# A change to a kernel

A Trainium2 kernel in raw Bass. Each change is traced through the code before it is run; then its result is given, and at the end why.

## The inputs

The reference program's inputs, by name, type and shape:

~~~text
L0_attn_hidden_states: float32 [2, 1024, 512]
L0_attn_qkv_w: float32 [12288, 512]
L0_attn_out_w: float32 [512, 4096]
L0_attn_gate_w: float32 [4096, 512]
L0_attn_norm_w: float32 [4096]
L0_ffn_gate_t: int32 [1792, 512]
L0_ffn_up_t: int32 [1792, 512]
L0_ffn_down_t: int32 [512, 1792]
L0_ffn_gate_s: float32 [1792]
L0_ffn_up_s: float32 [1792]
L0_ffn_down_s: float32 [512]
~~~

## The kernel

This version passes the check below. Parts that the changes do not touch are left out, as marked.

~~~python
from contextlib import ExitStack
import concourse.bass as bass
from concourse import mybir
from concourse.alu_op_type import AluOpType as ALU
P = 128
BATCH, SEQ, HID = 2, 1024, 512
TOK = BATCH * SEQ
HEADS, HD = 32, 128
FF = 1792
LN_EPS = 1e-5
RMS_EPS = 1e-5
SEG = 512
NSEG = TOK // SEG
HALVES = SEQ // SEG
CH = SEG // P
BT = SEQ // P
# ... lines 17 to 21 left out
KK, QQ, VV, GG = range(4)
# ... lines 23 to 31 left out
OUT11, OUT22, OUT12, OUT21 = range(4)
OUT_AT = {OUT11: (0, 0), OUT22: (1, 1), OUT12: (0, 1), OUT21: (1, 0)}
FG = FF // (2 * P)
FSTEPS = FG * NSEG
# ... lines 36 to 73 left out
def wait(eng, sem, value):
    if isinstance(value, int) and value <= 0:
        return
    eng.wait_ge(sem, value)
def sandwich_kernel(nc, x, w_attn, w_out, norm_w, tables, w_ints, ffn_scales, down_s, out):
    ctx = ExitStack()
    with ctx:
        def sem(name):
            return ctx.enter_context(nc.semaphore(name))
        def sb(name, shape, dt=F32, scope=ctx):
            return scope.enter_context(nc.sbuf_tensor(name, shape, dt))
        y = sb("y", [P, BT, HID])
        ident = sb("ident", [P, P])
# ... lines 87 to 112 left out
        proj = [bank(f"proj{b}") for b in range(4)]
        sc = [bank("sc0"), bank("sc1")]
        yp = [bank("yp0"), bank("yp1")]
# ... lines 116 to 119 left out
        normed, xt_done = sem("normed"), sem("xt_done")
# ... lines 121 to 124 left out
        piece_in = [sem("piece_in0"), sem("piece_in1")]
        piece_step, piece_sd_ready = sem("piece_step"), sem("piece_sd_ready")
        piece_normed, piece_turned, piece_kept = sem("piece_normed"), sem("piece_turned"), sem("piece_kept")
        piece_mixed, piece_hi_done, piece_lo_done = sem("piece_mixed"), sem("piece_hi_done"), sem("piece_lo_done")
        piece_hi_out, piece_lo_out = sem("piece_hi_out"), sem("piece_lo_out")
# ... lines 130 to 171 left out
        hid_done, hhi_done, hlo_done = sem("hid_done"), sem("hhi_done"), sem("hlo_done")
        down_done, y2acc_done = sem("down_done"), sem("y2acc_done")
        final_done, y2_scaled = sem("final_done"), sem("y2_scaled")
        last_done, out_sent = sem("last_done"), sem("out_sent")
# ... lines 176 to 199 left out
        piece = sb("piece", [P, 2 * NB * P], scope=two)
# ... lines 201 to 203 left out
        tiles = piece[:, 0:2 * HID].rearrange("p (t n) -> p t n", t=2)
# ... lines 205 to 220 left out
        h_hi = [sb(f"h_hi{j}", [P, 2, SEG], F32R, three) for j in range(2)]
        h_lo = [sb(f"h_lo{j}", [P, 2, SEG], F32R, three) for j in range(2)]
        draw = sb("draw", [P, 2, HID], I32, three)
        d_hi = sb("d_hi", [P, 2, HID], F32R, three)
        d_lo = sb("d_lo", [P, 2, HID], F32R, three)
# ... lines 226 to 235 left out
        y2_last = sb("y2_last", [P, BT, HID], scope=three)
        ds = sb("ds", [P, HID], scope=three)
        three.close()
        x_t = [x_t0, x_t1]
# ... lines 240 to 245 stand in the diff
        attn_first = nc.dram_tensor("attn_first", (BT, P, HID), F32).ap()
        mid_first = nc.dram_tensor("mid_first", (BT, P, HID), F32).ap()
# ... lines 248 to 257 left out
        def chunk(c):
            return slice(c * P, (c + 1) * P)
# ... lines 260 to 277 left out
        norm_c = [2 * HALVES + NSEG + s for s in range(NSEG)]
        def normed_count(number, t):
            return CH * number + t + 1
        @block.sync
        def _(sp):
# ... lines 283 to 317 left out
            def activations(b, i):
                sp.wait_ge(proj_done, products_until(PAIRS - 1, GG, i))
                sp.wait_ge(piece_hi_out, 16 * 2 * CH)
                sp.wait_ge(piece_lo_out, 16 * 2 * CH)
# ... lines 322 to 414 left out
            sp.dma_start(ds[:, :], down_s.partition_broadcast(P)).then_inc(ds_in, 16)
# ... lines 416 to 428 left out
            for s in range(2):
                sp.wait_ge(final_done, CH * (s + 1))
                sp.dma_start(out_tiles[s], y_first[:, tiles_of(s)]).then_inc(out_sent, 16)
            for t in range(CH):
# ... lines 433 to 439 stand in the diff
        def _(pool):
            def combine_weights(w, kind):
# ... lines 442 to 445 left out
                pool.tensor_tensor(ws[:, 0], raw[:, slot, A_21], raw[:, slot, A_22],
                                   ALU.add).then_inc(s_step, 1)
# ... lines 448 to 471 left out
            def query_decay(n, s, h):
# ... lines 473 to 477 left out
                pool.tensor_tensor(qd[:, s, h].rearrange("p (c n) -> p c n", c=CH),
                                   q[:, h, half(s)].rearrange("p (c n) -> p c n", c=CH),
                                   decay.unsqueeze(1).to_broadcast([P, CH, P]),
                                   ALU.mult).then_inc(qd_done, 1)
            def add_squares(a, s, h, first=False):
# ... lines 483 to 488 left out
                pool.tensor_tensor(total, total, sq[:, h], ALU.add).then_inc(ss_done, 1)
# ... lines 490 to 493 left out
            def add_tile(i):
                pool.wait_ge(tile_y_in, 16 * (i + 1))
                pool.wait_ge(tile_x_in, 16 * (i + 1))
                pool.tensor_tensor(tile_a[:, :], tile_a[:, :], tile_b[:, :], ALU.add).then_inc(tile_added, 1)
            def window(w, first=False, next_weights=True, rms_of=None, tile=None, part=None):
# ... lines 499 to 510 left out
                query_decay(w, 0, 0)
# ... lines 512 to 524 stand in the diff
                if tile is not None:
                    add_tile(tile)
# ... lines 527 to 537 left out
            def split_piece(j):
                pool.wait_ge(piece_hi_done, j + 1)
                pool.tensor_tensor(piece_lo.bitcast(F32R), piece_lo, piece_hi.bitcast(F32),
                                   ALU.subtract).then_inc(piece_lo_done, 1)
# ... lines 542 to 560 left out
            def add_residual(s):
                pool.wait_ge(xres_in[s], 16)
                for t in range(CH):
                    pool.wait_ge(normed, normed_count(norm_a[s], t))
                    at = (s % 2) * CH + t
                    pool.tensor_tensor(y[:, at], y[:, at], xres_last[:, at], ALU.add).then_inc(mid_added, 1)
# ... lines 567 to 570 left out
            def down_split_lo(n):
                pool.wait_ge(dhi_done, n + 1)
                pool.tensor_tensor(d_lo[:, :, :], draw[:, :, :].bitcast(F32),
                                   d_hi[:, :, :].bitcast(F32), ALU.subtract).then_inc(dlo_done, 1)
            def hidden_lo(m, par, t):
                pool.wait_ge(hhi_done, 2 * m + t + 1)
                pool.tensor_tensor(h_lo[par][:, t], hid[:, t], h_hi[par][:, t].bitcast(F32),
                                   ALU.subtract).then_inc(hlo_done, 1)
            def hidden(m, par, split=None, down=None):
                for t in range(2):
                    if down is not None and t == 1:
                        down_split_lo(down)
                    hidden_lo(m, par, t)
                    if split is not None:
                        ffn_split_lo(split, t)
            def last_residual(s):
                for t in range(CH):
                    at = (s % 2) * CH + t
                    tile = mid[s // 2][:, at]
                    pool.wait_ge(normed, normed_count(norm_c[s], t))
                    pool.tensor_tensor(tile, tile, y2[s // 2][:, at], ALU.add).then_inc(final_done, 1)
            pool.memset(ident[:, :], 0.0).then_inc(const_done, 1)
# ... lines 593 to 639 left out
            def ffn_step(m):
                n = m // 2
                if m % 2 == 0:
                    hidden(m, 0)
                else:
                    hidden(m, 1, split=n + 1 if n + 1 < ROUNDS else None, down=n)
            for m in range(3, 22):
                ffn_step(m)
# ... lines 648 to 654 left out
                if m == 21:
                    last_residual(1)
# ... lines 657 to 669 stand in the diff
                act.wait_ge(var_ready, number + 1)
                act.activation(stdev[:, number % 4], var_eps[:, number % 4],
                               ACT.Sqrt).then_inc(sd_ready, 1)
            def normalise(src, dst, number, tiles=range(CH)):
                act.wait_ge(scale_ready, number + 1)
                for t in tiles:
                    act.activation(dst(t), src(t), ACT.Identity,
                                   bias=shift[:, number % 4, t:t + 1],
                                   scale=rstd[:, number % 4, t:t + 1]).then_inc(normed, 1)
            def y_tile(s):
                return lambda t: y[:, (s % 2) * CH + t]
            ring = sc + yp
            def plain_hi(t):
                act.wait_ge(xt_done, t + 1)
                act.activation(xb[:, B_11:B_21 + 1:B_21 - B_11, 0, :, chunk(t)],
# ... lines 685 to 711 left out
            def split_hi_s(w, kind):
                act.wait_ge(s_step, 4 * kinds_until(w, kind))
                mate_product(w, kind, 3)
                act.activation(w_hi[kind % 2][:, S_1:S_4 + 1], ws[:, :, :, :],
                               ACT.Copy).then_inc(whi_s_done, 1)
# ... lines 717 to 720 left out
            def keep_s1(w, kind):
# ... lines 722 to 735 left out
            def activate(w, kind, out_block):
                n = kinds_until(w, kind)
                dst = projected(kind, out_block)
                if out_block == OUT11:
                    act.wait_ge(proj_done, products_until(w, kind, 2))
                    src = blocks_view(kind, chain(kind, 0)[:, :])
                else:
                    act.wait_ge({OUT22: c22_done, OUT12: c12_done, OUT21: c21_done}[out_block], n)
                    src = dst
                if kind == GG:
                    act.activation(dst, src, ACT.Sigmoid).then_inc(gate_done, 1)
                else:
                    act.activation(dst, src, ACT.Silu).then_inc(silu_done, 1)
# ... lines 749 to 756 left out
            def square(a, s, h):
                act.wait_ge(attn_done, att_until(a, s, h))
                wait(act, ss_done, att_until(a, s, h) - 2)
                act.activation(sq[:, h], sc[h][:, :], ACT.Square).then_inc(sq_done, 1)
            def gated_hi(a, s, h):
                act.wait_ge(gated_done, att_until(a, s, h))
                wait(act, yproj_done, BT * a + CH * s)
                act.activation(g_hi[:, h], g[:, h, half(s)], ACT.Copy).then_inc(ghi_done, 1)
            def look_at_ints(c):
                act.wait_ge(max_done, c + 1)
                act.wait_ge(piece_hi_out, 16 * 2 * CH)
                act.dma_start(check[:, :], w_blocks[c]).then_inc(check_in, 16)
            def save_first(s):
                act.wait_ge(normed, normed_count(norm_a[s], CH - 1))
                act.dma_start(attn_first[s * CH:(s + 1) * CH].rearrange("t p h -> p t h"),
                              y[:, tiles_of(s)]).then_inc(attn_out[s], 16)
# ... lines 773 to 792 left out
            def tile_hi(i):
                act.wait_ge(tile_turned, i + 1)
                act.activation(tile_b[:, :].bitcast(F32R), yp[0][:, :], ACT.Copy).then_inc(tile_hi_done, 1)
            def store_tile(i):
# ... lines 797 to 799 left out
                act.wait_ge(tile_lo_done, i + 1)
                act.dma_start(x_t_first[i, :, 1].rearrange("p h n -> p (h n)"),
                              tile_a[:, :]).then_inc(tile_lo_out, 16)
            def load_piece(j, u):
                wait(act, piece_hi_out, 16 * j)
                for s in range(HALVES):
                    act.dma_start(tiles[:, s], x_pairs[u, HALVES + s]).then_inc(piece_in[s], 16)
            def piece_root(j):
                act.wait_ge(piece_step, 7 * j + 5)
                act.activation(tile_stdev[:, :], tile_var[:, :], ACT.Sqrt).then_inc(piece_sd_ready, 1)
            def normalise_piece(j):
                act.wait_ge(piece_step, 7 * j + 7)
                for s in range(HALVES):
                    act.activation(tiles[:, s], tiles[:, s], ACT.Identity, bias=tile_shift[:, s:s + 1],
                                   scale=tile_rstd[:, s:s + 1]).then_inc(piece_normed, 1)
            def keep_piece(j):
                act.wait_ge(piece_turned, j + 1)
                wait(act, piece_lo_out, 16 * j)
                for m in range(2):
                    act.activation(mix[:, B_21 * m:B_21 * m + T_3 + 1:T_3],
                                   yp[0][:, 2 * P * m:2 * P * (m + 1)].rearrange("p (s n) -> p s n", s=HALVES),
                                   ACT.Copy).then_inc(piece_kept, 1)
            def piece_high(j):
                act.wait_ge(piece_mixed, 4 * (j + 1))
                act.activation(piece_hi, piece_lo,
                               ACT.Copy).then_inc(piece_hi_done, 1)
            def store_high(j):
                act.wait_ge(piece_hi_done, j + 1)
                act.dma_start(piece_blocks[0, j],
                              piece_hi.bitcast(F32).rearrange("p (b n) -> p b n", b=NB)).then_inc(piece_hi_out, 16)
            def store_low(j):
                act.wait_ge(piece_lo_done, j + 1)
                act.dma_start(piece_blocks[1, j], mix[:, :, :]).then_inc(piece_lo_out, 16)
# ... lines 833 to 840 left out
            def window(w, next_weights=True, checks=None, first_done=False, finish=None, begin=None,
                       part=None, next_part=None, into_ffn=False):
# ... lines 843 to 845 left out
                keep_s1(w, KK)
                if first_done:
                    square_root(norm_a[0])
# ... lines 849 to 865 stand in the diff
                activate(w, KK, OUT12)
# ... lines 867 to 876 stand in the diff
                    for s in range(HALVES):
                        normalise(y_tile(s), y_tile(s), norm_a[s])
                        save_first(s)
                activate(w, QQ, OUT11)
                keep_s1(w, VV)
# ... lines 882 to 892 stand in the diff
                split_hi_a(w, GG)
                activate(w, QQ, OUT21)
                square(a, 1, 0)
# ... lines 896 to 910 stand in the diff
                    act.wait_ge(wlo_a_done, kinds_until(w, GG))
                    act.dma_start(fraw[:, :, :, :, :], w_ffn[0]).then_inc(fraw_in, 16)
                keep_s1(w, GG)
                activate(w, VV, OUT22)
                if next_weights:
                    split_hi_s(w + 1, KK)
                activate(w, VV, OUT12)
# ... lines 918 to 923 stand in the diff
                if begin is not None:
                    keep_mid(begin)
                if into_ffn:
                    ffn_split_hi(0, 0, None)
# ... lines 928 to 933 stand in the diff
                if next_weights:
                    split_hi_a(w + 1, QQ)
                activate(w, GG, OUT21)
            def first_window():
                keep_s1(0, KK)
                keep_s1(0, QQ)
                block_hi(T_3)
                block_hi(T_1)
                activate(0, KK, OUT11)
                block_hi(B_22)
                block_hi(T_4)
                activate(0, KK, OUT22)
                split_hi_s(0, VV)
                split_hi_a(0, VV)
                activate(0, KK, OUT12)
                activate(0, KK, OUT21)
# ... lines 950 to 1020 left out
            def down_convert(n):
                act.wait_ge(draw_in, 16 * (n + 1))
                act.activation(draw[:, :, :].bitcast(F32), draw[:, :, :], ACT.Copy)\
                    .then_inc(dcv_done, 1)
            def down_split_hi(n, d):
                act.wait_ge(dcv_done, n + 1)
                wait(act, down_done, 4 * d)
                act.activation(d_hi[:, :, :], draw[:, :, :].bitcast(F32), ACT.Copy)\
                    .then_inc(dhi_done, 1)
            def ffn_silu(m, t):
                act.wait_ge(fproj_done, 4 * m + 2 * t + 1)
                wait(act, hlo_done, 2 * m + t - 1)
                act.activation(hid[:, t], ffn_ps[2 * t][:, :], ACT.Silu,
                               scale=fs[:, t:t + 1]).then_inc(fsilu_done, 1)
            def hidden_hi(m, par, t):
# ... lines 1036 to 1045 stand in the diff
                if down is not None:
                    down_convert(down)
                for t in range(2):
                    if down is not None and t == 1:
                        down_split_hi(down, m - 1)
                    ffn_silu(m, t)
                    if split is not None:
                        ffn_split_hi(split, t, m)
                    hidden_hi(m, par, t)
# ... lines 1055 to 1058 left out
            def numbered_step(m, turn=None):
                n = m // 2
                following = n + 1 if n + 1 < ROUNDS else None
                if m % 2 == 0:
                    ffn_step(m, 0, scales=n, convert=following, turn=turn)
                else:
                    ffn_step(m, 1, split=following, down=n, turn=turn)
# ... lines 1066 to 1103 left out
            numbered_step(9)
            numbered_step(10, turn=2)
            normalise_b(3)
            numbered_step(11)
            numbered_step(12, turn=3)
            for m in range(13, 18):
                numbered_step(m)
            square_root(norm_c[0])
            numbered_step(18)
            final_norm(0)
            numbered_step(19)
            numbered_step(20)
            square_root(norm_c[1])
            numbered_step(21)
            final_norm(1)
            with act.Fori(FG + 4, ROUNDS - 1) as n:
# ... lines 1120 to 1129 stand in the diff
            def tile_statistics(src, number, t):
                dve.bn_stats(stats[:, number % 4, t], src(t)).then_inc(ln_own, 1)
                own[0] += 1
            def norm_variances(number, extra=None):
# ... lines 1134 to 1139 left out
                if extra is None:
                    dve.tensor_scalar(var_eps[:, z], meanvar[:, z, :, 1], LN_EPS, None,
                                      ALU.add).then_inc(var_ready, 1)
                else:
                    dve.tensor_tensor(var_eps[:, z], meanvar[:, z, :, 1], extra,
                                      ALU.add).then_inc(var_ready, 1)
# ... lines 1146 to 1149 left out
            def norm_scales(number):
# ... lines 1151 to 1155 left out
                dve.scalar_tensor_tensor(shift[:, z], meanvar[:, z, :, 0], -1.0, rstd[:, z],
                                         ALU.mult, ALU.mult).then_inc(scale_ready, 1)
# ... lines 1158 to 1187 left out
            def scale_out_weights(a):
                dve.wait_ge(ow_in, 16 * (a + 1))
                dve.wait_ge(norm_in, 16 * (a + 1))
                for h in range(2):
                    dve.tensor_scalar(ow[:, h], ow[:, h], nw[:, h:h + 1], None,
                                      ALU.mult).then_inc(ow_scaled, 1)
            def keep_s2(w, kind):
                dve.wait_ge(proj_done, products_until(w, kind, 6))
                dve.wait_ge(s1_done, kinds_until(w, kind))
                dve.tensor_tensor(projected(kind, OUT21), blocks_view(kind, chain(kind, 1)[:, :]),
                                  projected(kind, OUT12), ALU.add).then_inc(s2_done, 1)
            def keep_s3(w, kind):
                dve.wait_ge(proj_done, products_until(w, kind, 5))
                dve.tensor_tensor(projected(kind, OUT22), blocks_view(kind, chain(kind, 1)[:, :]),
                                  projected(kind, OUT12), ALU.add).then_inc(s3_done, 1)
            def finish_22(w, kind):
# ... lines 1204 to 1206 left out
                dve.tensor_tensor(c22, blocks_view(kind, chain(kind, 2)[:, :]), c22,
                                  ALU.add).then_inc(c22_done, 1)
            def finish_12(w, kind):
                dve.wait_ge(proj_done, products_until(w, kind, 3))
                c12 = projected(kind, OUT12)
                dve.tensor_tensor(c12, blocks_view(kind, chain(kind, 1)[:, :]), c12,
                                  ALU.add).then_inc(c12_done, 1)
            def finish_21(w, kind):
# ... lines 1215 to 1217 left out
                dve.tensor_tensor(c21, blocks_view(kind, chain(kind, 2)[:, :]), c21,
                                  ALU.add).then_inc(c21_done, 1)
# ... lines 1220 to 1228 left out
            def turn_v(n, s, h):
                if h == 0:
                    dve.wait_ge(v_in, 16 * QUADS * (2 * n + 1 + s))
                wait(dve, attn_done, att_until(n - 1, s, 1))
                dve.transpose(v[:, s, :, h].rearrange("p c (i d) -> p c i d", i=QUADS),
                              v_tok[:, :, h].rearrange("p i c t -> p c i t")).then_inc(v_done, 1)
            def decay_scores(n, s, h):
# ... lines 1236 to 1241 left out
                dve.tensor_tensor(pd[:, s, h], sc[h][:, :].rearrange("p (c n) -> p c n", c=CH),
                                  mask.unsqueeze(1).to_broadcast([P, CH, P]),
                                  ALU.mult).then_inc(pdec_done, 1)
            def keep_b(n):
                dve.tensor_copy(b_prev[:, :], table[:, TAB_B:TAB_B + 2]).then_inc(b_kept, 1)
            def update_state(a, s, h):
# ... lines 1248 to 1251 left out
                for c in range(CH - s):
# ... lines 1253 to 1257 left out
                    dve.scalar_tensor_tensor(state[:, h, c], state[:, h, (c - 1) % CH],
                                             b_prev[:, h:h + 1], new,
                                             ALU.mult, ALU.add).then_inc(state_done, 1)
            def gate(a, s, h):
# ... lines 1262 to 1264 left out
                dve.tensor_tensor(at, sc[h][:, :], at, ALU.mult).then_inc(gated_done, 1)
            def add_out(a, t, first=False):
                dve.wait_ge(yproj_done, BT * a + t + 1)
                if first:
                    dve.tensor_copy(y[:, t], yp[t % 2][:, :]).then_inc(yacc_done, 1)
                else:
                    dve.tensor_tensor(y[:, t], yp[t % 2][:, :], y[:, t], ALU.add).then_inc(yacc_done, 1)
# ... lines 1272 to 1279 left out
            def rms(b, psum):
                dve.wait_ge(ssum_done, b + 1)
                dve.tensor_scalar(rms_term[:, b * BT:(b + 1) * BT], psum[:, 0:BT],
                                  LN_EPS / (HEADS * HD), LN_EPS * RMS_EPS,
                                  ALU.mult, ALU.add).then_inc(rms_ready, 1)
# ... lines 1285 to 1292 left out
            def statistics_of(i, n):
# ... lines 1294 to 1299 left out
                dve.tensor_scalar(tile_var[:, 0:1], tile_meanvar[:, 0, 1:2], LN_EPS, None,
                                  ALU.add).then_inc(tile_step, 1)
            def scales_of(i):
# ... lines 1303 to 1305 left out
                dve.scalar_tensor_tensor(tile_shift[:, 0:1], tile_meanvar[:, 0, 0:1], -1.0, tile_rstd[:, 0:1],
                                         ALU.mult, ALU.mult).then_inc(tile_step, 1)
            def tile_lo(i):
                dve.wait_ge(tile_hi_done, i + 1)
                dve.wait_ge(tile_mid_out, 16 * (i + 1))
                dve.tensor_tensor(tile_a[:, :].bitcast(F32R), yp[0][:, :], tile_b[:, :],
                                  ALU.subtract).then_inc(tile_lo_done, 1)
            def statistics_of_piece(j, n):
                for s in range(HALVES):
# ... lines 1315 to 1324 stand in the diff
                dve.wait_ge(piece_sd_ready, j + 1)
                dve.reciprocal(tile_rstd[:, :], tile_stdev[:, :]).then_inc(piece_step, 1)
                dve.wait_ge(piece_step, 7 * j + 6)
                dve.scalar_tensor_tensor(tile_shift[:, :], tile_meanvar[:, :, 0], -1.0, tile_rstd[:, :],
                                         ALU.mult, ALU.mult).then_inc(piece_step, 1)
            def mix_piece(j):
                dve.wait_ge(piece_kept, 2 * (j + 1))
                dve.tensor_tensor(mix[:, T_1], mix[:, T_3], mix[:, B_11], ALU.subtract).then_inc(piece_mixed, 1)
                dve.wait_ge(piece_mixed, 4 * j + 1)
                dve.tensor_tensor(mix[:, T_2], mix[:, B_22], mix[:, T_1], ALU.subtract).then_inc(piece_mixed, 1)
                dve.tensor_tensor(mix[:, T_3], mix[:, B_22], mix[:, T_3], ALU.subtract).then_inc(piece_mixed, 1)
                dve.wait_ge(piece_mixed, 4 * j + 2)
                dve.tensor_tensor(mix[:, T_4], mix[:, B_21], mix[:, T_2], ALU.subtract).then_inc(piece_mixed, 1)
            def window(w, first=False, checks=None, rms_of=None, ends_first=False, finish=None, begin=None,
                       part=None, next_part=False):
                a = w - 1
                if rms_of is not None:
                    rms(rms_of, yp[0])
# ... lines 1343 to 1347 left out
                if rms_of is not None:
                    norm_scales(norm_a[0])
# ... lines 1350 to 1369 stand in the diff
                    look_at_block(checks, 0)
                update_state(a, 1, 0)
# ... lines 1372 to 1376 left out
                finish_12(w, QQ)
                if first and rms_of is not None:
# ... lines 1379 to 1384 stand in the diff
                add_out(a, 2, first)
                if checks is not None:
# ... lines 1387 to 1406 left out
                add_out(a, 5, first)
# ... lines 1408 to 1415 stand in the diff
                finish_12(w, GG)
                turn_v(w, 0, 1)
                if ends_first:
                    first_statistics((4, 5))
# ... lines 1420 to 1427 stand in the diff
                finish_22(0, KK)
# ... lines 1429 to 1447 left out
                turn_v(0, 0, 0)
                turn_v(0, 0, 1)
                decay_scores(0, 1, 0)
                keep_s3(0, GG)
                finish_22(0, GG)
# ... lines 1453 to 1460 stand in the diff
                dve.wait_ge(x_first_in[t], 16)
                tile_statistics(y_tile(0), 0, t)
# ... lines 1463 to 1518 left out
            def new_scales(n):
                wait(dve, hid_done, 4 * n)
# ... lines 1521 to 1523 left out
            def hidden(m, t):
                dve.wait_ge(fproj_done, 4 * m + 2 * t + 2)
                dve.wait_ge(fsilu_done, 2 * m + t + 1)
                dve.scalar_tensor_tensor(hid[:, t], ffn_ps[2 * t + 1][:, :], fs[:, 2 + t:3 + t],
                                         hid[:, t], ALU.mult, ALU.mult).then_inc(hid_done, 1)
            def y2_tile(seg, t):
                return y2[seg // 2][:, (seg % 2) * CH + t]
            def add_down(d, seg, t, first=False):
                dve.wait_ge(down_done, 4 * d + t + 1)
                tile = y2_tile(seg, t)
                if first:
                    dve.tensor_copy(tile, yp[t % 2][:, :]).then_inc(y2acc_done, 1)
                else:
                    dve.tensor_tensor(tile, yp[t % 2][:, :], tile, ALU.add).then_inc(y2acc_done, 1)
            def statistics_c(s, tiles):
                for t in tiles:
                    tile = y2_tile(s, t)
                    if s == 2:
                        dve.wait_ge(y2_scaled, t + 1)
                    else:
                        step = 2 * FG * (s // 2) + 2 * (FG - 1) + s % 2
                        dve.wait_ge(y2acc_done, CH * step + t + 1)
                        dve.tensor_tensor(tile, tile, ds[:, :], ALU.mult).then_inc(ln_own, 1)
                        own[0] += 1
                        dve.wait_ge(ln_own, own[0])
                    tile_statistics(lambda t: y2_tile(s, t), norm_c[s], t)
            def ffn_step(m, segs, scales=None, first=(False, False), turn=None):
                if scales is not None:
                    new_scales(scales)
                for t in range(2):
                    hidden(m, t)
                    if turn is not None:
                        mid_lo(turn, (2 * t, 2 * t + 1))
                    for u in range(2):
                        add_down(m - 2 + t, segs[t], 2 - 2 * t + u, first[t])
            def numbered_step(m, turn=None):
                ffn_step(m, [2 * (d // (2 * FG)) + d % 2 for d in (m - 2, m - 1)],
                         scales=m // 2 if m % 2 == 0 else None,
                         first=[d % (2 * FG) < 2 for d in (m - 2, m - 1)], turn=turn)
# ... lines 1563 to 1609 left out
            numbered_step(15)
            statistics_c(0, (0, 1))
            numbered_step(16)
            statistics_c(0, (2, 3))
            norm_variances(norm_c[0])
            numbered_step(17)
            statistics_c(1, (0, 1))
            numbered_step(18)
            norm_scales(norm_c[0])
            statistics_c(1, (2, 3))
            norm_variances(norm_c[1])
            for m in range(19, 22):
                numbered_step(m)
            norm_scales(norm_c[1])
            with dve.Fori(FG + 4, ROUNDS - 1) as n:
# ... lines 1625 to 1646 stand in the diff
                                  ALU.mult, ALU.add).then_inc(ln_own, 1)
                own[0] += 1
# ... lines 1649 to 1654 stand in the diff
                terms = []
                for s, m in zip(stationary, moving):
                    terms.append((s[0], m[0]))
                    if drop != "moving":
# ... lines 1659 to 1661 left out
                for n, (s, m) in enumerate(terms):
                    last = pe.matmul(psum, s, m, start=start and n == 0, stop=n == len(terms) - 1,
                                     skip_group_check=more)
                if done is not None:
                    last.then_inc(done, 1)
            def product(w, kind, i, x_wait=False):
# ... lines 1668 to 1671 left out
                if i == 6:
                    pe.wait_ge(wlo_s_done, n)
                    if kind == KK:
                        wait(pe, gate_done, gates_until(w - 1, OUT11) if not (isinstance(w, int) and w == 0) else 0)
                    else:
                        pe.wait_ge(silu_done, silus_until(w, kind - 1, OUT11))
# ... lines 1678 to 1716 left out
            def attend(a, s, h):
                pe.wait_ge(qd_done, att_until(a, s, h))
                pe.wait_ge(state_done, states_until(a, s, h))
                for c in range(CH):
                    inter = c > 0 or s > 0
                    last = pe.matmul(sc[h][:, chunk(c)], v[:, s, c, h], pd[:, s, h, c],
                                     start=True, stop=not inter)
                    if inter:
                        last = pe.matmul(sc[h][:, chunk(c)], state[:, h, (c - 1) % CH],
                                         qd[:, s, h, chunk(c)], start=False, stop=True)
                last.then_inc(attn_done, 1)
            def project_out(a, t, tile=None, downs=0, part=None):
# ... lines 1729 to 1737 left out
                if downs:
                    pe.wait_ge(y2acc_done, downs - 1 + t % 2)
# ... lines 1740 to 1751 left out
            def transpose_x(src, psum, count):
                pe.wait_ge(normed, count)
# ... lines 1754 to 1805 left out
            def turn_piece(a, i, j):
                pe.wait_ge(piece_normed, 2 * (j + 1))
                wait(pe, yacc_done, BT * a - 1)
                for m in range(2):
                    for s in range(HALVES):
                        last = pe.transpose(yp[0][:, chunk(2 * m + s)], tiles[:, s, chunk(2 * m + i)],
                                            ident[:, :])
                last.then_inc(piece_turned, 1)
            def window(w, x_wait=False, rms_of=None, tile=None, part=None):
                a = w - 1
                if rms_of is not None:
                    sums_of_squares(rms_of, yp[0])
# ... lines 1818 to 1825 left out
                product(w, KK, 3, x_wait)
                attend(a, 0, 0)
# ... lines 1828 to 1837 stand in the diff
                product(w, QQ, 5)
                product(w, VV, 1)
# ... lines 1840 to 1845 left out
                attend(a, 1, 0)
# ... lines 1847 to 1850 left out
                attend(a, 1, 1)
# ... lines 1852 to 1902 left out
            def ffn_unit(narrow, m, seg, u, new_round=None):
                t, up = u // 2, u % 2
                if new_round is not None and up == 0:
                    pe.wait_ge(fhi_done if narrow else flo_done, 2 * new_round + t + 1)
                wait(pe, hid_done, 2 * (m - 1) + t + 1)
# ... lines 1908 to 1912 left out
            def project_down(narrow, d, par, t, new_round=None, outs=None):
                if t == 0:
                    pe.wait_ge(hlo_done, 2 * d + 2)
                    if new_round is not None:
                        pe.wait_ge(dhi_done if narrow else dlo_done, new_round + 1)
                if outs is not None:
                    pe.wait_ge(yacc_done, BT * last + outs - 1 + t % 2)
                wait(pe, y2acc_done, 4 * d + t - 1)
# ... lines 1921 to 1924 left out
            def ffn(narrow):
                def units(m, t, seg):
                    for u in range(2):
                        ffn_unit(narrow, m, seg, 2 * t + u, m // 2 if m % 2 == 0 else None)
                def down(d, tiles=range(CH), outs=None):
                    for t in tiles:
                        project_down(narrow, d, d % 2, t, d // 2 if d % 2 == 0 else None, outs)
                def ffn_step(m, seg, turn=None):
                    for t in range(2):
                        units(m, t, seg)
                        if turn is not None:
                            mid_transposes(turn, (2 * t, 2 * t + 1))
                        if t == 0:
                            down(m - 2, (2, 3))
                        else:
                            down(m - 1, (0, 1))
# ... lines 1941 to 1962 left out
                down(1, (0, 1), outs=BT)
                for m in range(3, 2 * FG):
                    ffn_step(m, m % 2, {10: 2, 12: 3}.get(m))
                for m in range(2 * FG, 2 * FG + 8):
                    if m < 2 * FG + 2:
                        pe.wait_ge(xlo_done, CH * (m % 2 + 1))
                    ffn_step(m, 2 + m % 2)
                with pe.Fori(FG + 4, ROUNDS - 1) as n:
                    for j in range(2):
                        for t in range(2):
                            for u in range(2):
                                ffn_unit(narrow, 2 * n + j, 2 + j, 2 * t + u, n if j == 0 else None)
                            for u in range(2):
                                if t == 0:
                                    project_down(narrow, 2 * n + j - 2, j, 2 + u)
# ... lines 1978 to 1986 stand in the diff
                ffn(True)
# ... lines 1988 to 2034 left out
~~~

## The check

Each version is built for the chip and then run in the instruction-level simulator with its race detector on. The run must end, and the outputs must be finite and agree with the reference within bounds. A version can fail by a data race, a semaphore race, a deadlock, NaN or inf, wrong values, a read of memory that it has not written, or a refusal by the build. The simulator fills memory that was never written with NaN and refuses most reads of bytes that still belong to an earlier tile. The race detector takes semaphore waits and drains, with what follows from them, as order. Queue order serves between TensorE's matmuls and transposes, except in the row-tile case below; on another engine it does not order a compute instruction's write after an earlier compute instruction's read, whatever the distance. It also counts as data races, when nothing orders them, two engines on one PSUM bank and 32-partition quadrant, reads included; two matmuls from different row tiles of one tiling mode into one bank and quadrant; and two Pool instructions in which different Q7 cores both read or both write the same 16 partitions, the cores being counted from each operand's start partition. A wait on an engine's compute instruction covers its earlier compute instructions. Most reads of SBUF or PSUM bytes last written under another tensor's name are refused, padding included.

## Change 1, to the kernel above

~~~diff
--- before.py
+++ after.py
@@ -240,6 +240,7 @@
         mid = [y_first, y]
         y2 = [y2_first, y2_last]
         ffn_ps = proj
+        last_ps = proj[0:2] + yp
         k_blocks = nc.dram_tensor("k_blocks", (HALVES, QUADS, QUAD, QUADS, 2 * CH * QUAD), F32).ap()
         v_blocks = nc.dram_tensor("v_blocks", (HALVES, QUADS, QUAD, QUADS, 2 * CH * QUAD), F32).ap()
         x_blocks = nc.dram_tensor("x_blocks", (NB, P, 2, RT, SEG), F32).ap()
@@ -433,7 +434,10 @@
                 sp.wait_ge(final_done, 2 * CH + t + 1)
                 sp.dma_start(out_tiles[2, :, t], y[:, t]).then_inc(out_sent, 16)
             for t in range(CH):
-                sp.wait_ge(last_done, t + 1)
+                if t == 2:
+                    sp.wait_ge(final_done, 3 * CH + 1)
+                else:
+                    sp.wait_ge(last_done, min(t + 1, 3))
                 sp.dma_start(out_tiles[3, :, t], y[:, CH + t]).then_inc(out_sent, 16)
             sp.wait_ge(out_sent, 16 * (2 + 2 * CH))
         @block.gpsimd
@@ -512,13 +516,13 @@
                 split_lo_s(w, GG)
                 split_lo_a(w, GG)
                 add_squares(a, 1, 0, first)
-                if part is not None:
-                    split_piece(part)
                 if next_weights:
                     combine_weights(w + 1, KK)
                 gated_lo(a, 1, 0)
                 gated_lo(a, 1, 1)
                 query_decay(w, 0, 1)
+                if part is not None:
+                    split_piece(part)
                 add_squares(a, 1, 1)
                 query_decay(w, 1, 0)
                 query_decay(w, 1, 1)
@@ -657,13 +661,18 @@
             with pool.Fori(FG + 4, ROUNDS - 1) as n:
                 hidden(2 * n, 0)
                 hidden(2 * n + 1, 1, split=n + 1, down=n)
-            ffn_step(FSTEPS - 2)
-            ffn_step(FSTEPS - 1)
+            final = FSTEPS - 1
+            ffn_step(final - 1)
+            down_split_lo(final // 2)
+            hidden_lo(final, 1, 0)
             for t in range(CH):
                 pool.wait_ge(y2acc_done, CH * (FSTEPS - 2) + t + 1)
                 pool.tensor_tensor(y2_last[:, t], y2_last[:, t], ds[:, :],
                                    ALU.mult).then_inc(y2_scaled, 1)
+            hidden_lo(final, 1, 1)
             last_residual(2)
+            pool.wait_ge(normed, normed_count(norm_c[3], 0))
+            pool.tensor_tensor(y[:, CH + 2], y[:, CH + 2], y2_last[:, CH + 2], ALU.add).then_inc(final_done, 1)
         @block.scalar
         def _(act):
             def square_root(number):
@@ -849,17 +858,17 @@
                     square_root(norm_a[1])
                 if finish is not None:
                     tile_root(finish)
+                activate(w, KK, OUT11)
+                keep_s1(w, QQ)
                 if part is not None:
                     piece_root(part)
-                activate(w, KK, OUT11)
-                keep_s1(w, QQ)
                 split_out_hi(a)
                 if finish is not None:
                     normalise_tile(finish)
+                split_hi_s(w, VV)
+                activate(w, KK, OUT22)
                 if part is not None:
                     normalise_piece(part)
-                split_hi_s(w, VV)
-                activate(w, KK, OUT22)
                 square(a, 0, 0)
                 gated_hi(a, 0, 0)
                 split_hi_a(w, VV)
@@ -867,10 +876,10 @@
                 activate(w, KK, OUT21)
                 if finish is not None:
                     tile_hi(finish)
+                square(a, 0, 1)
+                gated_hi(a, 0, 1)
                 if part is not None:
                     keep_piece(part)
-                square(a, 0, 1)
-                gated_hi(a, 0, 1)
                 if checks is not None:
                     look_at_ints(checks + 1)
                 if first_done:
@@ -882,11 +891,7 @@
                 activate(w, QQ, OUT22)
                 if finish is not None:
                     store_tile(finish)
-                if part is not None:
-                    piece_high(part)
                 k_decay(w, 1, 0)
-                if part is not None:
-                    store_high(part)
                 k_decay(w, 1, 1)
                 split_hi_s(w, GG)
                 activate(w, QQ, OUT12)
@@ -896,15 +901,15 @@
                 k_decay(w, 0, 0)
                 k_decay(w, 0, 1)
                 square(a, 1, 1)
+                if part is not None:
+                    piece_high(part)
                 activate(w, VV, OUT11)
                 gated_hi(a, 1, 0)
                 gated_hi(a, 1, 1)
+                if part is not None:
+                    store_high(part)
                 if checks is not None:
                     look_at_ints(checks + 2)
-                if part is not None:
-                    store_low(part)
-                if next_part is not None:
-                    load_piece(w, next_part)
                 if begin is not None:
                     load_tile(begin)
                 if into_ffn:
@@ -918,6 +923,8 @@
                 if next_weights:
                     split_hi_a(w + 1, KK)
                 activate(w, VV, OUT21)
+                if next_part is not None:
+                    load_piece(w, next_part)
                 if into_ffn:
                     ffn_convert(0)
                 activate(w, GG, OUT11)
@@ -928,6 +935,8 @@
                 activate(w, GG, OUT22)
                 if into_ffn:
                     ffn_split_hi(0, 1, None)
+                if part is not None:
+                    store_low(part)
                 if next_weights:
                     split_hi_s(w + 1, QQ)
                 activate(w, GG, OUT12)
@@ -1036,10 +1045,10 @@
                 act.wait_ge(hid_done, 2 * m + t + 1)
                 wait(act, down_done, 4 * (m - 1))
                 act.activation(h_hi[par][:, t], hid[:, t], ACT.Copy).then_inc(hhi_done, 1)
-            def final_norm(s):
+            def final_norm(s, tiles=range(CH)):
                 def tile(t):
                     return y2[s // 2][:, (s % 2) * CH + t]
-                normalise(tile, tile, norm_c[s])
+                normalise(tile, tile, norm_c[s], tiles)
             def ffn_step(m, par, scales=None, convert=None, split=None, down=None, turn=None):
                 if scales is not None:
                     act.wait_ge(fs_ready, scales + 1)
@@ -1120,10 +1129,16 @@
                 ffn_step(2 * n, 0, scales=n, convert=n + 1)
                 ffn_step(2 * n + 1, 1, split=n + 1, down=n)
             numbered_step(FSTEPS - 2)
-            numbered_step(FSTEPS - 1)
+            final = FSTEPS - 1
+            down_convert(final // 2)
+            down_split_hi(final // 2, final - 1)
+            for t in range(2):
+                ffn_silu(final, t)
+                hidden_hi(final, 1, t)
             square_root(norm_c[2])
             final_norm(2)
             square_root(norm_c[3])
+            final_norm(3, (2, 3))
         @block.vector
         def _(dve):
             own = [0]
@@ -1315,10 +1330,11 @@
                     dve.wait_ge(piece_in[s], 16 * (j + 1))
                     dve.bn_stats(tile_stats[:, s], tiles[:, s]).then_inc(piece_step, 1)
                 dve.wait_ge(piece_step, 7 * j + 2)
-                keep_b(n)
+                turn_v(n, 1, 0)
                 for s in range(HALVES):
                     dve.bn_aggr(tile_meanvar[:, s], tile_stats[:, s]).then_inc(piece_step, 1)
                 dve.wait_ge(piece_step, 7 * j + 4)
+                turn_v(n, 1, 1)
                 dve.tensor_scalar(tile_var[:, :], tile_meanvar[:, :, 1], LN_EPS, None,
                                   ALU.add).then_inc(piece_step, 1)
             def scales_of_piece(j):
@@ -1350,20 +1366,18 @@
                     norm_scales(norm_a[1])
                 if finish is not None:
                     scales_of(finish)
-                if part is not None:
-                    scales_of_piece(part)
                 keep_s3(w, KK)
                 scale_out_weights(a)
                 finish_22(w, KK)
                 finish_12(w, KK)
+                if part is not None:
+                    scales_of_piece(part)
                 gate(a, 0, 0)
                 finish_21(w, KK)
                 keep_s2(w, QQ)
                 gate(a, 0, 1)
                 if finish is not None:
                     tile_lo(finish)
-                if part is not None:
-                    mix_piece(part)
                 turn_k(w, 1, 0)
                 turn_k(w, 1, 1)
                 if checks is not None:
@@ -1379,6 +1393,8 @@
                     dve.wait_ge(attn_out[0], 16)
                 add_out(a, 0, first)
                 finish_21(w, QQ)
+                if part is not None:
+                    mix_piece(part)
                 gate(a, 1, 0)
                 add_out(a, 1, first)
                 keep_s2(w, VV)
@@ -1408,8 +1424,6 @@
                 decay_scores(w, 1, 1)
                 if begin is not None:
                     statistics_of(begin, w)
-                elif next_part:
-                    statistics_of_piece(w, w)
                 else:
                     keep_b(w)
                 turn_v(w, 0, 0)
@@ -1420,8 +1434,11 @@
                 add_out(a, 6, first)
                 finish_21(w, GG)
                 add_out(a, 7, first)
-                turn_v(w, 1, 0)
-                turn_v(w, 1, 1)
+                if next_part:
+                    statistics_of_piece(w, w)
+                else:
+                    turn_v(w, 1, 0)
+                    turn_v(w, 1, 1)
             def first_window():
                 keep_s2(0, KK)
                 keep_s3(0, KK)
@@ -1453,8 +1470,7 @@
                 decay_scores(0, 1, 1)
                 finish_12(0, GG)
                 finish_21(0, GG)
-                turn_v(0, 1, 0)
-                turn_v(0, 1, 1)
+                keep_b(0)
                 statistics_of_piece(0, 0)
             dve.memset(ints_max[:, :], 0.0).then_inc(max_done, 1)
             for t in range(CH):
@@ -1625,22 +1641,35 @@
                 for j in range(2):
                     ffn_step(2 * n + j, (2 + j, 3 - j), scales=n if j == 0 else None)
             numbered_step(FSTEPS - 2)
-            numbered_step(FSTEPS - 1)
+            final = FSTEPS - 1
+            def scale_down(t):
+                dve.wait_ge(down_done, CH * final + t + 1)
+                dve.tensor_tensor(y2_tile(3, t), last_ps[t][:, :], ds[:, :], ALU.mult).then_inc(y2acc_done, 1)
+            def statistics_last(t):
+                dve.wait_ge(y2acc_done, CH * final + t + 1)
+                tile_statistics(lambda t: y2_tile(3, t), norm_c[3], t)
             for t in range(2, CH):
-                add_down(FSTEPS - 2, 2, t)
-            for t in range(2):
-                add_down(FSTEPS - 1, 3, t)
-            statistics_c(2, range(CH))
+                add_down(final - 2, 3, t)
+            hidden(final, 0)
+            for t in range(CH):
+                add_down(final - 1, 2, t)
+            statistics_c(2, (0, 1))
+            hidden(final, 1)
+            statistics_c(2, (2, 3))
             norm_variances(norm_c[2])
-            statistics_c(3, (0, 1))
+            scale_down(0)
             norm_scales(norm_c[2])
-            for t in range(2, CH):
-                add_down(FSTEPS - 1, 3, t)
-                statistics_c(3, (t,))
+            scale_down(1)
+            statistics_last(0)
+            scale_down(2)
+            statistics_last(1)
+            scale_down(3)
+            statistics_last(2)
+            statistics_last(3)
             norm_variances(norm_c[3])
             norm_scales(norm_c[3])
             dve.wait_ge(scale_ready, norm_c[3] + 1)
-            for t in range(CH):
+            for t in range(2):
                 tile = y2_tile(3, t)
                 dve.tensor_scalar(tile, tile, rstd[:, norm_c[3] % 4, t:t + 1],
                                   shift[:, norm_c[3] % 4, t:t + 1],
@@ -1649,6 +1678,9 @@
                 dve.wait_ge(ln_own, own[0])
                 dve.tensor_tensor(mid[1][:, CH + t], mid[1][:, CH + t], tile,
                                   ALU.add).then_inc(last_done, 1)
+            dve.wait_ge(normed, normed_count(norm_c[3], 1))
+            dve.tensor_tensor(mid[1][:, BT - 1], mid[1][:, BT - 1], y2_tile(3, CH - 1),
+                              ALU.add).then_inc(last_done, 1)
         @block.tensor
         def _(pe):
             def split_product(psum, stationary, moving, done=None, drop=None, start=True, more=False):
@@ -1828,10 +1860,10 @@
                 product(w, KK, 4, x_wait)
                 if tile is not None:
                     turn_tile(a, tile)
+                product(w, QQ, 6)
+                attend(a, 0, 1)
                 if part is not None:
                     turn_piece(a, part, a)
-                product(w, QQ, 6)
-                attend(a, 0, 1)
                 product(w, QQ, 7)
                 product(w, QQ, 2)
                 contributions(a, 1, 0)
@@ -1978,9 +2010,25 @@
                                 else:
                                     project_down(narrow, 2 * n + j - 1, 1 - j, u, n if j == 1 else None)
                 ffn_step(FSTEPS - 2, 2)
-                ffn_step(FSTEPS - 1, 3)
-                down(FSTEPS - 2, (2, 3))
-                down(FSTEPS - 1)
+                final = FSTEPS - 1
+                down(final - 2, (2, 3))
+                units(final, 0, 3)
+                down(final - 1)
+                units(final, 1, 3)
+                for t in range(CH):
+                    if t < 2:
+                        pe.wait_ge(hid_done, 2 * final + 1)
+                        pe.wait_ge(y2acc_done, CH * (final - 1))
+                    else:
+                        pe.wait_ge(y2acc_done, CH * (final - 1) + t + 1)
+                    pe.matmul(last_ps[t][:, :], ident[:, :], y2_last[:, CH + t], start=True, stop=False,
+                              skip_group_check=True)
+                pe.wait_ge(hlo_done, 2 * final + 2)
+                for t in range(CH):
+                    split_product(last_ps[t][:, :],
+                                  [(h_hi[1][:, f, chunk(t)], h_lo[1][:, f, chunk(t)]) for f in range(2)],
+                                  [(d_hi[:, f], d_lo[:, f]) for f in range(2)],
+                                  down_done, "moving" if narrow else None, start=False, more=True)
             with pe.If(needs_lo == 1):
                 ffn(False)
             with pe.Else():
~~~

### Trace

1. Hunks, in order.
- `last_ps = proj[0:2] + yp`: names four existing banks.
- SP tail: tile 2 of segment 3 waits on `final_done`, the others on `last_done`.
- Pool window: `split_piece` moves behind `combine_weights(w + 1, KK)`, two `gated_lo` and `query_decay(w, 0, 1)`.
- Pool tail: last step unrolled; one extra residual into `y[:, CH + 2]`.
- ACT window: `piece_root`, `normalise_piece`, `keep_piece`, `piece_high`, `store_high`, `load_piece` and `store_low` all move later. `store_low` used to stand before `load_piece` and now stands after it.
- ACT tail: last step unrolled, `final_norm(3, (2, 3))`.
- DVE: `keep_b` and `turn_v` change places around `statistics_of_piece`; `scales_of_piece` and `mix_piece` move later; tail rewritten with `scale_down`.
- PE: `turn_piece` moves after `attend(a, 0, 1)`; the last down projection accumulates in `last_ps`.

2. SP tail counts. `last_residual(0..2)` gives `final_done` 12, and the added Pool instruction gives 13 = `3 * CH + 1`. `last_done` reaches 2 from `range(2)` and 3 from the `BT - 1` tile. The waits are 1, 2, 13 on `final_done`, and `min(4, 3)` = 3. Each increment of one semaphore comes from one engine, so the counts agree.

3. Tail step numbers. FG = 7, NSEG = 4, so FSTEPS = 28 and `final` = 27, a step of segment 3. After DVE's step 26, `add_down(25, 3, 2..3)` brings `y2acc_done` to 104. Then `add_down(26, 2, t)` brings 105 to 108, and `scale_down` 109 to 112. Pool waits 104+t+1 before scaling segment 2, which agrees. `statistics_last` waits 108+t+1, which agrees.

4. Do the identity matmuls overwrite a live bank? `last_ps[0]` and `last_ps[1]` are `ffn_ps[0]` and `ffn_ps[1]`, last read by `ffn_silu(27, 0)` and `hidden(27, 0)`. PE waits `hid_done` 55, the latter's increment, which itself waited `fsilu_done`. For t = 2, 3 the wait is 107 and 108, so yp[0] and yp[1] have been read by `add_down(26, 2, 2)` and `(…, 3)`. The operands `y2_last[:, CH + t]` are complete at 104. The group opens with `start=True` over the whole bank, and the later terms use `start=False`; the four groups have four banks. The PSUM page's zero-region rule is kept.

5. Can the tail lock up? ACT `down_split_hi(13, 26)` waits `down_done` 104, which PE reaches with `down(25, (2, 3))` before any step-27 unit. PE `down(26)` waits `dhi_done`/`dlo_done` 14 and `hlo_done` 54; Pool posts the low part right after step 26. DVE `statistics_c(2, (0, 1))` waits for Pool scaling, which follows `hidden_lo(27, 1, 0)`; that needs `hhi_done` 55, ACT's t = 0 work, which needs `hidden(27, 0)`, already issued on DVE. The second `hidden_lo` follows the scaling and needs `hidden(27, 1)`. No cycle.

6. Normalising half a segment: `final_norm(3, (2, 3))` posts `normed` for tiles 2 and 3 as the first two counts of `norm_c[3]`. Pool waits count 0 and touches tile `CH + 2`; DVE waits count 1 and touches `BT - 1`. The tiles match.

7. Piece chain in the window. `piece_root` waits `piece_step` 7j+5, and DVE's `scales_of_piece` waits for it, later than before on both engines. PE `turn_piece` waits `piece_normed`; ACT `keep_piece` follows `gated_hi(a, 0, 1)`, whose inputs come from `attend(a, 0, 1)`, now ahead of the turn. `mix_piece` waits 2(j+1) keeps. Later `project_out` into yp[0] must follow the keep; its lines are left out. Nothing printed closes a circle.

8. `statistics_of_piece` at the window's end waits for `piece_in`. `load_piece` stands behind `activate(w, VV, OUT21)` on ACT, and DVE has passed the VV finishes by then. `keep_b` still runs once per window, and `turn_v(n, 1, 0..1)` likewise. In the first window, `keep_b(0)` is written out. These agree.

9. Who still uses the piece buffer when `load_piece` refills it? `load_piece(w, …)` writes `tiles[:, s]`, a view of `piece[:, 0:2 * HID]`, after `wait(act, piece_hi_out, 16 * j)`. That wait shows that the refill collides with `piece_hi`, the source of `store_high`. The view lines of `piece_hi` and `mix` are left out, but the wait has no other purpose than this reuse. `piece_hi` has a second reader: Pool's `split_piece`, which subtracts `piece_hi.bitcast(F32)` and posts `piece_lo_done`. `piece_hi_out` covers the writer `piece_high` and the DMA read, not Pool's read; both readers only follow `piece_hi_done`.

10. What ordered Pool's read before the refill formerly? `store_low(part)` began with `act.wait_ge(piece_lo_done, j + 1)` and stood directly ahead of `load_piece` on ACT. Now ACT goes `store_high`, `look_at_ints`, `keep_s1(w, GG)`, `activate(w, VV, OUT22)`, `split_hi_s(w + 1, KK)`, `activate(w, VV, OUT12)`, `split_hi_a(w + 1, KK)`, `activate(w, VV, OUT21)`, `load_piece`, and only after GG's OUT22 `store_low`. The direct wait comes after the write it must precede.

11. Is there an indirect order? `split_hi_s(w + 1, KK)` waits `s_step` from `combine_weights(w + 1, KK)`. Formerly that instruction followed `split_piece` on Pool; now it precedes it, so that cover is gone too. DVE's projection and output work leans on PE, which needs `gated_lo(a, 1, 0)` and `(a, 1, 1)`, again ahead of `split_piece`. What Pool posts after it in the printed lines is `ss_done` for (a,1,1) and `qd_done` for (w,1,0) and (w,1,1). `square(a, 1, 1)` needs only the count two earlier, and `attend(w, …)` runs in the next window. `split_lo_s/a(w, GG)` are also ahead. Left-out lines (`mate_product`, `split_hi_a`, the middle of PE's window) cannot be read, but the printed Pool semaphores give no path.

12. Concrete trip, w = 1, part = 1, next_part = 2 if so called: store_high(1) takes `piece_hi_out` to 32, and `load_piece(1, 2)` waits 16·1 only. If the count w denotes the piece before, the refill does not wait even for this store; the call passes j = w and the call lines are left out. With either numbering, Pool's read of this window's `piece_hi` is not awaited. In timing the subtraction would usually have finished, so values would likely be right; the detector judges by semaphores.

13. Other moves: `keep_piece` waits `piece_lo_out` 16j, still posted by the previous window's `store_low`, and `activations` waits all 128. Both hold.

14. Weighing. The tail closes on its counts. The fault expected first is the unordered pair of Pool's `split_piece` read of `piece_hi` and ACT's `load_piece` DMA write of `tiles`, the wait on `piece_lo_done` having moved behind the load. The forecast is a data race; a hidden wait is what could overturn it.

Verdict before the run: it fails with a data race (chance of passing: 20 in 100).

### Result

The version failed with a data race.

~~~text
RaceCondition: Single-core race (core 0)
WRITE(piece) without proper synchronization with prior op READ(piece) which is Pool instruction #77, but this WRITE is only synchronized with Pool instructions through #75. The current op is SDMA packets on HWDGE queue of Activation (qActDynamicHW) engines 0,1,2,3,4,5,6,7,8,9,10,11,12,13,14,15 (#3 on engine 0).
Prior Instruction I-821 :  PL TensorTensor wait:S[piece_hi_done]>=1 out=[dt.float32r@piece_set+896:[[1792, 128], [1, 896]]] in=[dt.float32@piece_set+896:[[1792, 128], [1, 896]], dt.float32@piece_set:[[1792, 128], [1, 896]]] op=AluOpType.subtract  update:S[piece_lo_done]++1
Current Instruction I-2312 : ACT DMACopy wait:S[piece_hi_out]>=16 out=[dt.float32@piece_set:[[1792, 128], [1, 512]]] in=[dt.float32@x_set+589824:[[512, 128], [1, 512]]] queue=qActDynamicHW mode=Copy oob_is_err=True cce_op=AluOpType.bypass single_packet=False ant_dge_precooked=True  update:S[piece_in0]+=16
~~~

## Trying a fix

Steps 9 to 11 found this: Pool #77 is `split_piece(0)`, and the DMA is `load_piece(1, …)`. Tiles also span columns 896 to 1023 of `piece_lo`, so `store_low` must precede the refill; a wait alone would lose data. Its earlier place also precedes `load_tile`.

~~~diff
--- before.py
+++ after.py
@@ -911,4 +911,6 @@
                 if checks is not None:
                     look_at_ints(checks + 2)
+                if part is not None:
+                    store_low(part)
                 if begin is not None:
                     load_tile(begin)
@@ -936,6 +938,4 @@
                 if into_ffn:
                     ffn_split_hi(0, 1, None)
-                if part is not None:
-                    store_low(part)
                 if next_weights:
                     split_hi_s(w + 1, QQ)
~~~

`store_low` waits `piece_lo_done` before ACT reaches `load_piece`, and its reads precede the refill's writes on the same rings, as before the change. The new risk is a deadlock, since `split_piece` now runs later on Pool. Its predecessors seem to need only ACT work already issued: `gated_hi`, `split_hi_a(w, GG)` and the QQ activations. Left-out waits and a hidden race elsewhere in the large change remain possible, but a pass is likely. Chance of passing: 83 in 100.

The patched version passed the check.

The run confirms that the pair is ordered and that the other hunks pass along with it, though no run tested them alone; the patched version was not run on a chip. The patch cures the fault and gives up only the later place of `store_low`. The forecast's "seem to need only ACT work already issued" guessed at left-out Pool waits; the run showed no deadlock. `load_piece` still has no wait on `piece_lo_out`, so its order after the low store's read rests on the rings, which give it only where one DMA engine carries both accesses to the same bytes. The try's "columns 896 to 1023 of `piece_lo`" are columns of `piece`: by the message `piece_lo` starts at offset 896, so they are its first 128.

## Why change 1 failed

The deciding rule is the check's: only waits and drains, with what follows from them, order a DMA issued from ACT after an earlier read by Pool. `piece_hi_out` shows that `store_high` finished; it says nothing about Pool, because the store and the subtraction both depend only on `piece_hi_done`. Before the change, the wait on `piece_lo_done` in `store_low` stood ahead of the load on ACT and protected these lines.

A chip is likely harmed too (not run). The refill's second half overwrites part of what `store_low` sends from `mix`, apparently the same region as `piece_lo`, and the late store can send new x values.

The trace in hindsight. The forecast was right, and by the real cause.

Step 12 is false in its trip: "part = 1" and "takes `piece_hi_out` to 32". The message has `piece_hi_done>=1` and `piece_hi_out>=16`, so the piece is 0 and `store_high(0)` brings the count to 16. Its worry that the load might not wait for this store is settled: it does.

Step 9 rested on left-out view lines for `piece_hi`; the message confirms offset 0. Step 11 left `mate_product` and `split_hi_a` open; "only synchronized with Pool instructions through #75" settles that no hidden wait covered the read. The trace missed the likely overwrite of `mix` before `store_low`; the patched version issues that store first. So step 12's "values would likely be right" does not hold either: even with the subtraction finished in time, the late `store_low` can send columns that the refill has overwritten.

To carry over. When a store is moved past a refill of the same buffer, list every reader the store's own wait covered, compute engines included, and check that the refill still comes after each of them, and after the store's own read, over its whole column range.
